# A change to a kernel

A Trainium2 kernel in raw Bass. Each change is traced through the code before it is run; then its result is given, and at the end why.

## The inputs

From the reference program:

~~~python
kernel_name = 'mk_gnn_ffn_d4_gnn_r32_202eb6'
~~~

The reference program's inputs, by name, type and shape:

~~~text
x: float32 [3125, 256]
src: int32 [50000]
dst: int32 [50000]
L0_gnn_W: float32 [256, 256]
L0_gnn_att_src: float32 [4, 64]
L0_gnn_att_dst: float32 [4, 64]
L0_gnn_bias: float32 [256]
L0_ffn_router_w: float32 [8, 256]
L0_ffn_w1: float32 [8, 256, 256]
L0_ffn_b1: float32 [8, 256]
L0_ffn_w2: float32 [8, 256, 256]
L0_ffn_b2: float32 [8, 256]
L1_gnn_W1: float32 [256, 256]
L1_gnn_a1_src: float32 [4, 64]
L1_gnn_a1_dst: float32 [4, 64]
L1_gnn_W2: float32 [256, 256]
L1_gnn_a2_src: float32 [1, 256]
L1_gnn_a2_dst: float32 [1, 256]
L1_ffn_U_i: float32 [256, 256]
L1_ffn_V_i: float32 [256, 256]
L1_ffn_b_i: float32 [256]
L1_ffn_U_f: float32 [256, 256]
L1_ffn_V_f: float32 [256, 256]
L1_ffn_b_f: float32 [256]
L1_ffn_U_c: float32 [256, 256]
L1_ffn_V_c: float32 [256, 256]
L1_ffn_b_c: float32 [256]
L1_ffn_U_o: float32 [256, 256]
L1_ffn_V_o: float32 [256, 256]
L1_ffn_b_o: float32 [256]
L2_gnn_W1: float32 [256, 256]
L2_gnn_b1: float32 [256]
L2_gnn_W2: float32 [256, 256]
L2_gnn_b2: float32 [256]
L2_gnn_W3: float32 [256, 256]
L2_gnn_b3: float32 [256]
L2_ffn_Wr: float32 [256, 8]
L2_ffn_br: float32 [8]
L2_ffn_ln_g: float32 [8, 256]
L2_ffn_ln_b: float32 [8, 256]
L2_ffn_W1: float32 [8, 256, 1024]
L2_ffn_b1: float32 [8, 1024]
L2_ffn_W2: float32 [8, 1024, 256]
L2_ffn_b2: float32 [8, 256]
L3_gnn_W: float32 [256, 256]
L3_ffn_Wg: float32 [256, 8]
L3_ffn_bg: float32 [8]
L3_ffn_W1: float32 [8, 256, 512]
L3_ffn_b1: float32 [8, 512]
L3_ffn_W2: float32 [8, 512, 256]
L3_ffn_b2: float32 [8, 256]
~~~

## The kernel

This version passes the check below. Parts that the changes do not touch are left out, as marked.

~~~python
import concourse.bass as bass
from concourse import mybir
from contextlib import ExitStack, contextmanager
N, E, D = 3125, 50000, 256
P, T = 125, 25
HUGE = 1.0e30
CAP = 3.0e38
TOL = 2.0 ** -18
EPS = 1e-5
W, FOLD, ROWE = 17, 782, 3070
SLOTS = 56
ROWS, LINE, LIST = 4 * W, 32 * 5, 96 * 5
# ... lines 13 to 18 left out
class Sig:
    def __init__(self, sem):
        self.sem, self.count, self.base = sem, 0, 0
    def by(self, k=1, times=1):
        self.count += k * times
        return self.sem, k
    def at(self, n):
        return self.sem, self.base + n
    def now(self):
        return self.sem, self.count
class Bodies:
    def __init__(self, block):
        self.block, self.given = block, set()
    def body(self, name, of, fn):
        self.given.add(name)
        return of(fn)
    def tensor(self, fn):
        return self.body("tensor", self.block.tensor, fn)
    def vector(self, fn):
        return self.body("vector", self.block.vector, fn)
    def scalar(self, fn):
        return self.body("scalar", self.block.scalar, fn)
    def gpsimd(self, fn):
        return self.body("gpsimd", self.block.gpsimd, fn)
    def sync(self, fn):
        return self.body("sync", self.block.sync, fn)
    def fill(self):
        for name, of in (("tensor", self.tensor), ("vector", self.vector), ("scalar", self.scalar),
                         ("gpsimd", self.gpsimd), ("sync", self.sync)):
            if name not in self.given:
                of(lambda e: e.nop())
class Core:
    def __init__(self, nc, a):
# ... lines 52 to 68 stand in the diff
        return [self.sig(f"{name}{i}", "_soft") for i in range(n)]
    @contextmanager
    def block(self):
        with self.nc.Block() as block:
            bodies = Bodies(block)
            yield bodies
            bodies.fill()
    def sigs(self, name, n):
        return [self.sig(f"{name}{i}") for i in range(n)]
    def sb(self, ctx, shape, dt=f32):
        self.tensors += 1
        return ctx.enter_context(self.nc.sbuf_tensor(f"sb{self.tensors}", shape, dt))
    def bank(self, i, n=512, rows=128):
        return self.PS[0:rows, i, 0:n]
def broadcast_row(ap, parts):
    return ap.unsqueeze(0).broadcast_to([parts, ap.shape[0]])
def two_starts(e, out, src, sig):
    for lo, hi in ((0, 112), (112, P)):
        e.dma_start(out[lo:hi], src[lo:hi]).then_inc(*sig.by(16))
def indirect(ap):
    return bass.IndirectOffsetOnAxis(ap, 0)
def iota(e, out, pattern, base=0, up=0):
    return e.iota(out, pattern, base=base, channel_multiplier=up, allow_small_or_imprecise_dtypes=True)
class LayerNorm:
    def __init__(self, k, ctx, src, dst, tag="ln", loaded=None):
        self.loaded = loaded
        self.src, self.dst, self.k = src, dst, k
        self.st, self.mv, self.rs = k.sb(ctx, [P, T, 6]), k.sb(ctx, [P, T, 2]), k.sb(ctx, [P, T, 2])
        self.stats, self.root, self.normed = k.sig(tag + "_stats"), k.sig(tag + "_root"), k.sig(tag + "_normed")
    def vector(self, e):
        for t in range(T):
            if self.loaded is not None and t % 5 == 0:
# ... lines 101 to 113 left out
    def scalar(self, e):
        e.wait_ge(*self.stats.at(2))
        e.activation(self.rs[:, :, 0], self.mv[:, :, 1], ACT.Sqrt,
                     bias=self.k.epsc[0:P, :]).then_inc(*self.root.by())
# ... lines 118 to 126 left out
    def scalar_tile(self, e, t):
        e.wait_ge(*self.stats.at(3 * t + 2))
        e.activation(self.rs[:, t, 0:1], self.mv[:, t, 1:2], ACT.Sqrt,
                     bias=self.k.epsc[0:P, :]).then_inc(*self.root.by())
class Transposed:
# ... lines 132 to 135 left out
    def tensor(self, e):
        k = self.k
        for n in range(14):
            g, h = n // 2, n % 2
            if self.normed is not None:
# ... lines 141 to 189 left out
class SmallGemm:
# ... lines 191 to 193 left out
    def tensor(self, e):
        k, n = self.k, self.n
        self.turned.wait(e, 6)
        if self.free is not None:
# ... lines 198 to 215 left out
class EdgeTable:
    def __init__(self, k, c):
# ... lines 218 to 222 left out
        self.over = [k.sb(c, [P, 400]) for _ in range(3)]
# ... lines 224 to 294 left out
    def vector_first(self, e):
        vs, rec, sf, over = self.vs, self.rec, self.sf, self.over
# ... lines 297 to 317 left out
        for x in range(3):
            e.tensor_scalar(over[x][:, :], sf[:, :], float(FOLD * (x + 1)), None, ALU.is_ge).then_inc(*vs.by())
        for x in range(3):
            e.wait_ge(*vs.now())
            e.scalar_tensor_tensor(sf[:, :], over[x][:, :], -float(FOLD), sf[:, :], ALU.mult,
# ... lines 323 to 326 left out
        e.tensor_scalar(sf[:, :], over[0][:, :], 63.0, 1.0, ALU.mult, ALU.add).then_inc(*vs.by())
        e.wait_ge(*vs.now())
        e.scalar_tensor_tensor(sf[:, :], over[1][:, :], 4032.0, sf[:, :], ALU.mult, ALU.add).then_inc(*vs.by())
        e.wait_ge(*vs.now())
        e.scalar_tensor_tensor(rec[:, :, 2], over[2][:, :], 258048.0, sf[:, :], ALU.mult,
                               ALU.add).then_inc(*self.rec_set.by())
    def vector_second(self, e):
        vs, over = self.vs, self.over
# ... lines 335 to 345 left out
        e.tensor_tensor(over[0][:, :], self.next1[:, :], self.de[:, :], ALU.is_lt)
        e.tensor_tensor(over[1][:, :], self.next63[:, :], self.de[:, :], ALU.is_equal).then_inc(*vs.by())
        e.wait_ge(*vs.now())
        for x in range(2):
            e.tensor_reduce(self.bad[:, x:x + 1], over[x][:, :], AX.X, ALU.max).then_inc(*self.tallied.by())
# ... lines 351 to 381 left out
class Adjacency:
# ... lines 383 to 437 left out
    def scalar_fields(self, e, t):
# ... lines 439 to 451 left out
        e.activation(self.mask[:, :], self.A[:, 0:N], ACT.Relu, bias=self.huge[:, 0:1],
# ... lines 453 to 499 left out
def inverse_roots(k):
    nc = k.nc
    with ExitStack() as ctx:
        tmp = k.sb(ctx, [P, T, 3])
        vs, summed, rooted = k.sig("vstep"), k.sig("deg_ready"), k.sig("deg_rooted")
        with k.block() as block:
            @block.vector
            def _(e):
                e.tensor_scalar(tmp[:, :, 0], k.deg[:, :], 1.0, None, ALU.add)
                e.tensor_scalar(tmp[:, :, 1], k.deg[:, :], 1.0, None, ALU.max)
                e.tensor_scalar(tmp[:, :, 2], k.deg[:, :], 0.0, None, ALU.is_gt).then_inc(*summed.by())
                e.wait_ge(*rooted.at(1))
                e.reciprocal(k.dis0[:, :], tmp[:, :, 0])
                e.reciprocal(tmp[:, :, 1], tmp[:, :, 1]).then_inc(*vs.by())
                e.wait_ge(*vs.now())
                e.tensor_tensor(k.dis1[:, :], tmp[:, :, 1], tmp[:, :, 2], ALU.mult)
            @block.scalar
            def _(e):
                e.wait_ge(*summed.at(1))
                e.activation(tmp[:, :, 0:2], tmp[:, :, 0:2], ACT.Sqrt).then_inc(*rooted.by())
class Heads:
    def __init__(self, k, ctx, turned, WT, WN, AB, H, C, HA, SD):
        self.k, self.turned, self.H, self.C, self.HA, self.SD = k, turned, H, C, HA, SD
# ... lines 523 to 534 left out
    def ones(self):
        return self.HA[:, :, 0:self.terms].rearrange("p t (h c) -> p t h c", c=self.C + 1)
# ... lines 537 to 567 left out
    def scalar(self, e):
        k = self.k
        e.wait_ge(*self.ones_set.at(1))
        for i, ts in enumerate(PAIRS):
# ... lines 572 to 576 left out
            e.activation(self.HA[:, ts[0]:ts[0] + n, self.terms:self.terms + 2 * self.H],
                         k.PS[0:P, b:b + n, D:self.n], ACT.Copy).then_inc(*self.out.by())
    def vector(self, e):
        e.wait_ge(*self.out.at(13))
        e.tensor_copy(self.SD[:, :, :], self.HA[:, :, self.terms:self.terms + 2 * self.H]).then_inc(
            *self.terms_out.by())
class ToTable:
    def __init__(self, k, heads):
        self.k, self.heads, self.out = k, heads, k.sig("table_out")
    def sync(self, e):
        h = self.heads
        rows = self.k.HR.rearrange("(t p) c -> p t c", p=P)
        for i0, i1 in ((0, 4), (4, 7), (7, 10), (10, 12), (12, 13)):
            t0, t1 = 2 * i0, min(2 * i1, T)
            e.wait_ge(*h.out.at(i1))
            two_starts(e, rows[:, t0:t1, :], h.HA[:, t0:t1, 0:h.terms + h.H], self.out)
    def sync_end(self, e):
        e.wait_ge(*self.out.now())
def by_edges(k, HA, SD, loops, close, odd):
    nc = k.nc
    with ExitStack() as ctx:
# ... lines 598 to 633 left out
        close.signals(k)
        with k.block() as block:
# ... lines 636 to 693 left out
            def _(e):
# ... lines 695 to 703 left out
                def maxima(b):
                    ll, ds = k.PS[0:P, 4, 0:LIST].rearrange("p (e c) -> p e c", c=5), dms[b % 2]
                    d, s4 = SD[:, b, 4:8], SD[:, b, 0:4]
# ... lines 707 to 795 left out
                def sums(b):
                    s = k.PS[0:P, 6, 0:260].rearrange("p (h c) -> p h c", c=65)
                    e.wait_ge(*summed.at(b + 1))
                    if loops:
                        e.wait_ge(*self_exp.at(b + 1))
                        e.tensor_tensor(acc[:, :, :], HA[:, b, 0:260].rearrange("p (h c) -> p h c", c=65),
# ... lines 802 to 809 left out
                    close.vector_first(e, b, acc)
# ... lines 811 to 819 left out
                for i in range(T + 4):
# ... lines 821 to 830 left out
                    if 0 <= i - 3 < T:
                        close.vector_second(e, i - 3)
# ... lines 833 to 846 left out
            def _(e):
                for i in range(T + 4):
# ... lines 849 to 852 left out
                    if 0 <= i - 3 < T:
                        close.scalar(e, i - 3)
# ... lines 855 to 881 left out
            def _(e):
# ... lines 883 to 902 left out
                def turn(u, times, first=False):
                    e.wait_ge(dt_token.sem, 1).then_inc(dt_token.sem, -1)
                    for g in range(5):
                        if g >= 2 or (g == 0 and not first):
# ... lines 907 to 937 left out
                turn(0, 1, first=True)
# ... lines 939 to 960 left out
class CloseFirst:
    def __init__(self, k, ctx, bias):
        self.k, self.bias = k, bias
        self.rec, self.o, self.o2 = (k.sb(ctx, [P, 4, n]) for n in (1, 64, 64))
    def signals(self, k):
        self.vs, self.o_made, self.low_made, self.low_exp = (
            k.sig(s) for s in ("vstep", "o_made", "low_made", "low_exp"))
    def vector_first(self, e, b, acc):
# ... lines 969 to 976 left out
        e.tensor_tensor(o[:, :, :], o[:, :, :], self.bias[:, :].rearrange("p (h c) -> p h c", c=64),
# ... lines 978 to 983 left out
    def vector_second(self, e, b):
        x = self.k.X[:, b, :].rearrange("p (h c) -> p h c", c=64)
        e.wait_ge(*self.low_exp.at(b + 1))
        e.scalar_tensor_tensor(self.o[:, :, :], self.o[:, :, :], 0.0, self.o2[:, :, :], ALU.max,
                               ALU.add).then_inc(*self.vs.by())
        e.wait_ge(*self.vs.now())
        e.scalar_tensor_tensor(x, self.o[:, :, :], -1.0, x, ALU.add, ALU.add).then_inc(*self.vs.by())
class CloseSecond:
    def __init__(self, k, ctx, H1):
        self.H1, self.rec = H1, k.sb(ctx, [P, 4, 1])
    def signals(self, k):
        self.vs = k.sig("vstep")
    def vector_first(self, e, b, acc):
        vs, rec = self.vs, self.rec
        x = self.H1[:, b, :].rearrange("p (h c) -> p h c", c=64)
        e.tensor_scalar(rec[:, :, :], acc[:, :, 64:65], 1e-16, None, ALU.add).then_inc(*vs.by())
        e.wait_ge(*vs.now())
        e.reciprocal(rec[:, :, :], rec[:, :, :]).then_inc(*vs.by())
        e.wait_ge(*vs.now())
        e.tensor_tensor(x, acc[:, :, 0:64], rec[:, :, :].broadcast_to([P, 4, 64]), ALU.mult).then_inc(*vs.by())
        e.wait_ge(*vs.now())
        e.tensor_scalar(x, x, 0.0, None, ALU.max).then_inc(*vs.by())
    def scalar(self, e, b):
        pass
    def vector_second(self, e, b):
        pass
SETS = [range(0, 7), range(7, 13), range(13, 19), range(19, 25)]
class Counts:
    SLOTS = [0, 7, 0, 7]
# ... lines 1013 to 1019 stand in the diff
    def of(self, x, j):
        return self.ADS[:, self.SLOTS[x]:self.SLOTS[x] + len(SETS[x]), j * P:j * P + P]
    def sync(self, e):
        for x in range(2):
            self.load(e, x, self.early)
def dense_attention(k, counts, HA, SD, H1):
    nc = k.nc
    with ExitStack() as ctx:
        M, c1, c2, s2, s8, sc = (k.sb(ctx, [P, T]) for _ in range(6))
        s, d = SD[:, :, 0], SD[:, :, 1]
        flat = H1[:, :, :].rearrange("p t d -> p (t d)")
        SR, R1 = flat[:, 0:N], flat[:, N:2 * N]
        R2 = [k.sb(ctx, [P, 7 * P]) for _ in range(2)]
        negs = [k.sb(ctx, [P, N], bf16) for _ in range(3)]
        work = [k.sb(ctx, [P, 7 * P]) for _ in range(7)]
        rec = k.sb(ctx, [P, 7])
        units = [(x, j) for x in range(4) for j in range(T)]
        rows = [(v, g) for v in range(2) for g in GROUPS]
        halves = [(x, ts) for x in range(4) for ts in (SETS[x][0:4], SETS[x][4:])]
        ads_in, neg_in, neg_used = k.sigs("ads_in", 2), k.sigs("neg_in", 3), k.sig("neg_used")
        vs, terms_set, max_set = k.sig("vstep"), k.sig("terms_set"), k.sig("max_set")
        rows_full, rows_read, half_full, half_read = (
            k.sig(x) for x in ("rows_full", "rows_read", "half_full", "half_read"))
        relued, added, exped, masked = (k.sig(x) for x in ("relued", "added", "exped", "masked"))
        multiplied, sums_read = k.sig("multiplied"), k.sig("tiles_out")
        def span(x):
            return SETS[x][0] * P, len(SETS[x]) * P
        with k.block() as block:
            @block.sync
            def _(e):
# ... lines 1050 to 1056 left out
                counts.load(e, 2, ads_in[0])
                load_masks(range(16, 22))
                e.wait_ge(*masked.at(2 * T))
                counts.load(e, 3, ads_in[1])
                load_masks(range(22, T))
            @block.tensor
            def _(e):
# ... lines 1064 to 1076 left out
                for n, (v, ts) in enumerate(rows):
                    if n >= 8:
                        e.wait_ge(*rows_read.at(n - 7))
                    for x, t in enumerate(ts):
                        m = e.matmul(k.PS[0:P, n % 8, x * P:x * P + P], (sc, c1)[v][:, t:t + 1].broadcast_to([P, P]),
# ... lines 1082 to 1086 left out
                for u, (x, j) in enumerate(units):
# ... lines 1088 to 1092 left out
                    for n in range(len(SETS[x])):
                        if j == 0 and x > 0:
                            e.wait_ge(*sums_read.at(SETS[x - 1][0] + n + 1))
                        m = e.matmul(k.PS[0:P, n, 0:257], work[u % 7][:, n * P:n * P + P], HA[:, j, 0:257],
# ... lines 1097 to 1099 left out
            def _(e):
# ... lines 1101 to 1110 left out
                for u in range(len(units) + 3):
                    if u < len(units):
# ... lines 1113 to 1123 left out
                        e.activation(work[u % 7][:, 0:n], R1[:, lo:lo + n], ACT.Relu,
                                     bias=s8[:, j:j + 1]).then_inc(*relued.by())
                    if u >= 3:
# ... lines 1127 to 1130 left out
                        e.activation(w[:, 0:n], w[:, 0:n], ACT.Exp, bias=s2[:, j:j + 1]).then_inc(*exped.by())
            @block.vector
            def _(e):
# ... lines 1134 to 1138 left out
                def maxima_terms(x):
                    lo, hi = SETS[x][0], SETS[x][-1] + 1
                    m, c, dx = M[:, lo:hi], c2[:, lo:hi], SD[:, lo:hi, 1]
# ... lines 1142 to 1159 left out
                e.tensor_scalar(c1[:, :], d, 0.8, None, ALU.mult)
# ... lines 1161 to 1166 left out
                for u in range(len(units) + 3):
# ... lines 1168 to 1177 left out
                    if u >= 3:
# ... lines 1179 to 1182 left out
                        if u == 3:
                            e.wait_ge(*counts.early.now())
# ... lines 1185 to 1187 left out
                        e.scalar_tensor_tensor(v, v, CAP, counts.of(x, j), ALU.min, ALU.mult).then_inc(*masked.by())
# ... lines 1189 to 1195 left out
class AnyOrder:
    def __init__(self, k, ctx):
        self.k, nc = k, k.nc
        self.step, self.landed, self.slow = k.slow[0], k.slow[1 + k.unlisted % 3], k.slow
        k.unlisted += 1
# ... lines 1201 to 1279 left out
    def attention(self, ctx, H, C, HA, SD, loops, acc):
# ... lines 1281 to 1285 left out
        with k.block() as block:
            @block.vector
            def _(e):
                if loops:
                    e.tensor_copy(M[:, :, :], SD[:, :, 0:H])
# ... lines 1291 to 1324 left out
        d = SD[:, :, H:2 * H]
        with k.block() as block:
            @block.vector
            def _(e):
# ... lines 1329 to 1335 left out
                e.tensor_tensor(own[:, :, :], SD[:, :, 0:H], d, ALU.add).then_inc(step, 1)
# ... lines 1337 to 1352 left out
        with k.block() as block:
            @block.vector
            def _(e):
                for t in range(T):
                    out = acc[:, t, :].rearrange("p (h c) -> p h c", c=wide)
                    if loops:
                        e.tensor_tensor(out, HA[:, t, 0:H * wide].rearrange("p (h c) -> p h c", c=wide), own[:, t, :].unsqueeze(2).broadcast_to([P, H, wide]),
                                        ALU.mult)
                    else:
                        e.memset(out, 0.0)
        self.clear()
        with nc.Fori(0, 400) as i:
            self.chunk(i, True, True)
            with k.block() as block:
                @block.vector
                def _(e):
                    e.tensor_tensor(lg[:, :], self.hg[:, 260:260 + H], self.dm[:, 0:H], ALU.add).then_inc(step, 1)
                    e.wait_ge(step, 1)
                    e.scalar_tensor_tensor(lg[:, :], lg[:, :], 0.2, lg[:, :], ALU.mult, ALU.max).then_inc(step, 1)
                    e.wait_ge(step, 2)
                    e.tensor_tensor(lg[:, :], lg[:, :], self.dm[:, H:2 * H], ALU.subtract)
            with k.block() as block:
                @block.scalar
                def _(e):
                    e.activation(lg[:, :], lg[:, :], ACT.Exp)
            with k.block() as block:
                @block.vector
                def _(e):
                    v = self.hg[:, 0:H * wide].rearrange("p (h c) -> p h c", c=wide)
                    e.tensor_tensor(v, v, lg[:, :].unsqueeze(2).broadcast_to([P, H, wide]), ALU.mult)
# ... lines 1383 to 1399 stand in the diff
        def any_order():
            with ExitStack() as c:
                acc = k.sb(c, [P, T, 260])
                slow = AnyOrder(k, c)
                slow.degrees(k.deg)
                slow.attention(c, 4, 64, HA, SD, True, acc)
                close.signals(k)
                close_all(k, close, acc)
        either(k, lambda: by_edges(k, HA, SD, True, close, 0), any_order)
def close_all(k, close, acc):
    with k.block() as block:
        @block.vector
        def _(e):
            for t in range(T):
                close.vector_first(e, t, acc[:, t, :].rearrange("p (h c) -> p h c", c=65))
                close.vector_second(e, t)
        @block.scalar
        def _(e):
            for t in range(T):
                close.scalar(e, t)
def attention_layer_two(k, SD, H1):
    with ExitStack() as ctx:
        close = CloseSecond(k, ctx, H1)
        def any_order():
            with ExitStack() as c:
                acc = k.sb(c, [P, T, 260])
                slow, none = AnyOrder(k, c), k.sb(c, [P, N], f16)
                slow.attention(c, 4, 64, None, SD, False, acc)
                with k.block() as block:
                    @block.gpsimd
                    def _(e):
                        e.memset(none[:, :], 0.0)
                with k.block() as block:
                    @block.sync
                    def _(e):
                        for x in range(2):
                            for t in SETS[x]:
                                e.dma_start(k.ADJ16[t], none[:, :]).then_inc(slow.landed, 16)
                        e.wait_ge(slow.landed, 16 * 13)
                slow.clear()
                close.signals(k)
                close_all(k, close, acc)
        either(k, lambda: by_edges(k, None, SD, False, close, 1), any_order)
def attention_layer_three(k, counts, HB, SD, H1):
    def any_order():
        with ExitStack() as c:
            flat = counts.flat[:, 0:2 * T * 257].bitcast(f32)
            acc = flat[:, 0:T * 257].rearrange("p (t c) -> p t c", c=257)
            rec, o = k.sb(c, [P, T, 1]), k.sb(c, [P, D])
            slow = AnyOrder(k, c)
            with k.block() as block:
                @block.sync
                def _(e):
                    e.wait_ge(*counts.early.now())
                    rows = k.HR.rearrange("(t p) c -> p t c", p=P)
                    e.dma_start(rows[:, :, 0:257], HB[:, :, 0:257]).then_inc(slow.landed, 16)
                    e.dma_start(rows[:, :, 260:261], SD[:, :, 0:1],
                                allow_slow_non_contiguous=True).then_inc(slow.landed, 16)
                    e.wait_ge(slow.landed, 32)
            slow.clear()
            slow.attention(c, 1, 256, HB, SD, False, acc)
            with k.block() as block:
                @block.vector
                def _(e):
                    e.tensor_scalar(rec[:, :, :], acc[:, :, 256:257], 1e-16, None, ALU.add).then_inc(slow.step, 1)
                    e.wait_ge(slow.step, 1)
                    e.reciprocal(rec[:, :, :], rec[:, :, :]).then_inc(slow.step, 1)
                    for t in range(T):
                        e.wait_ge(slow.step, 2 + 2 * t)
                        e.tensor_tensor(o[:, :], acc[:, t, 0:256], rec[:, t, :].broadcast_to([P, D]),
                                        ALU.mult).then_inc(slow.step, 1)
                        e.wait_ge(slow.step, 3 + 2 * t)
                        e.tensor_tensor(k.X[:, t, :], k.X[:, t, :], o[:, :], ALU.add).then_inc(slow.step, 1)
            slow.clear()
    either(k, lambda: dense_attention(k, counts, HB, SD, H1), any_order)
def gat_stage(k, bias, src, WT, WN, AB, H, C, HA, SD, counts=None):
    first = bias is not None
    nc, a = k.nc, k.a
    with ExitStack() as c:
        XT = k.sb(c, [128, 2, N])
        norm = None
        if src is None:
            XN = k.sb(c, [P, T, D])
            x_in, bias_in = k.sigs("x_in", 5), k.sig("bias_in")
            norm = LayerNorm(k, c, k.X, XN, loaded=x_in if first else None)
            src = XN
        turned = Transposed(k, src, XT, norm.normed if norm else None)
        heads = Heads(k, c, turned, a[WT], a[WN], a[AB], H, C, HA, SD)
        table = ToTable(k, heads) if H == 4 else None
        edges = EdgeTable(k, c) if first else None
        with k.block() as block:
            @block.sync
            def _(e):
                if first:
                    edges.sync(e)
                heads.sync(e)
                if counts:
                    counts.sync(e)
                if first:
# ... lines 1499 to 1502 left out
                    e.dma_start(bias[:, :], broadcast_row(a["L0_gnn_bias"], P)).then_inc(*bias_in.by(16))
                if first:
# ... lines 1505 to 1508 left out
                if first:
# ... lines 1510 to 1512 left out
            def _(e):
                heads.gpsimd(e)
                if first:
# ... lines 1516 to 1519 left out
            def _(e):
                if first:
# ... lines 1522 to 1529 left out
                if first:
# ... lines 1531 to 1542 left out
            def _(e):
                if first:
# ... lines 1545 to 1548 left out
                if first:
                    edges.vector_second(e)
                heads.vector(e)
                if first:
                    edges.vector_third(e)
    k.over()
L, NC = 25, 125
FREE = 9
def recurrence(k):
    nc = k.nc
    with ExitStack() as ctx:
        XG = k.sb(ctx, [128, L, 6, NC])
        HS = k.sb(ctx, [128, L, 2, NC])
        V = k.sb(ctx, [128, 2, 6, 128])
        gate_inputs(k, XG, V)
        k.over()
        state = Sweeps(k, ctx, XG, HS, V)
        state.run(FREE, False)
        more = nc.values_load(state.go_on[0:1, 0:1], min_val=0, max_val=1)
        nc.all_engine_barrier(sem_only=True)
        with nc.If(more == 1):
            with nc.Fori(0, 4):
                some = nc.values_load(state.go_on[0:1, 0:1], min_val=0, max_val=1)
                nc.all_engine_barrier(sem_only=True)
                with nc.If(some == 1):
                    with nc.Fori(0, (NC - FREE) // 4):
                        flag = nc.values_load(state.go_on[0:1, 0:1], min_val=0, max_val=1)
                        nc.all_engine_barrier(sem_only=True)
                        with nc.If(flag == 1):
                            state.run(1, True)
        recurrence_out(k, HS)
    k.over()
# ... lines 1581 to 1710 left out
def gate_inputs(k, XG, V):
    nc, a = k.nc, k.a
    with ExitStack() as c:
        XT = k.sb(c, [128, 2, N])
        U = k.sb(c, [128, 2, 6, 128])
        bg = k.sb(c, [128, 6])
        XN = k.sb(c, [P, T, D])
        norm = LayerNorm(k, c, k.X, XN)
        turned = Transposed(k, XN, XT, norm.normed)
# ... lines 1720 to 1727 left out
        with k.block() as block:
# ... lines 1729 to 1751 left out
            def _(e):
# ... lines 1753 to 1755 left out
                for n in range(0, len(items), 2):
                    out, src, bias = views(n)
                    e.wait_ge(*full.at(n + 1))
                    e.activation(out, src, ACT.Identity, bias=bias).then_inc(*biased[0].by())
            @block.vector
            def _(e):
# ... lines 1762 to 1764 left out
                for n in range(1, len(items), 2):
                    out, src, bias = views(n)
                    e.wait_ge(*full.at(n + 1))
                    e.tensor_scalar(out, src, bias, None, ALU.add).then_inc(*biased[1].by())
def recurrence_out(k, HS):
    nc = k.nc
    with ExitStack() as ctx:
# ... lines 1772 to 1801 left out
class Convolution:
    RING = 8
    def __init__(self, k, ctx, XN, weights, biases, dis, loops):
        self.k, self.weights, self.biases, self.dis, self.loops = k, weights, biases, dis, loops
        self.layers = n = len(weights)
        self.XN, self.HS, self.base = XN, k.sb(ctx, [P, T, D]), None
# ... lines 1808 to 1812 left out
        self.bias = [k.sb(ctx, [P, D]) for _ in biases]
# ... lines 1814 to 1818 left out
        self.norm = LayerNorm(k, ctx, k.X, self.XN)
        self.end = LayerNorm(k, ctx, k.X, self.XN, "end")
        self.ad_in = k.sigs("ad_in", self.RING)
        self.w_in, self.bias_in = k.sigs("w_in", n), k.sigs("bias_in", max(1, len(biases)))
        (self.turned, self.xt_out, self.multiplied, self.hs_out, self.topped, self.based, self.summed, self.finished,
         self.top_made, self.top_turned, self.top_spread, self.scale_made, self.halved, self.rest, self.vs) = (
# ... lines 1825 to 1827 left out
    def sync(self, e):
        for n, w in enumerate(self.weights):
            e.dma_start(self.w[n][:, :, :], w.rearrange("(k p) n -> p k n", p=128)).then_inc(*self.w_in[n].by(16))
        for n, b in enumerate(self.biases):
            e.dma_start(self.bias[n][:, :], broadcast_row(b, P)).then_inc(*self.bias_in[n].by(16))
# ... lines 1833 to 1836 left out
    def tensor_turn(self, e, u):
        k, t = self.k, u % T
        if u < T:
            e.wait_ge(*self.norm.normed.at(t + 1))
            src = self.XN[:, t, :]
# ... lines 1842 to 1866 left out
    def tensor_sums(self, e, v, js):
# ... lines 1868 to 1872 left out
        for j in js:
            if t == 0 and j % 5 == 0:
                e.wait_ge(*self.rest.at(5 * n + j // 5 + 1))
# ... lines 1876 to 1930 left out
    def vector_rows(self, e, u):
# ... lines 1932 to 1935 left out
        if self.loops:
# ... lines 1937 to 1940 left out
            b = e.scalar_tensor_tensor(self.base[:, t, :], self.HS[:, t, :], self.dis[:, t:t + 1], self.bias[n][:, :],
# ... lines 1942 to 1947 left out
    def vector_scale(self, e, n):
# ... lines 1949 to 1967 left out
        for x, t0 in enumerate(range(0, T, 5)):
            e.wait_ge(*self.halved.at(5 * n + x + 1))
            e.scalar_tensor_tensor(self.lo[:, t0:t0 + 5, :], self.HS[:, t0:t0 + 5, :], sc[:, 0:1],
                                   self.hi[:, t0:t0 + 5, :], ALU.mult, ALU.subtract).then_inc(*self.rest.by())
# ... lines 1972 to 2006 left out
class UnlistedConvolution:
# ... lines 2008 to 2010 left out
    def layer(self, W, dis, norm, bias, finish):
        k, HS = self.k, self.HS
        with ExitStack() as c:
# ... lines 2014 to 2017 left out
            with k.block() as block:
                @block.sync
                def _(e):
                    e.dma_start(w[:, :, :], W.rearrange("(k p) n -> p k n", p=128)).then_inc(*w_in.by(16))
                    if bias is not None:
                        e.dma_start(b[:, :], broadcast_row(bias, P)).then_inc(*bias_in.by(16))
# ... lines 2024 to 2044 left out
            k.over()
# ... lines 2046 to 2053 left out
            k.over()
def normalised(k, XN):
    with ExitStack() as c:
        norm = LayerNorm(k, c, k.X, XN)
# ... lines 2058 to 2060 left out
def convolutions(k, XN):
    nc, a = k.nc, k.a
    def listed():
        with ExitStack() as c:
            Convolution(k, c, XN, [a[f"L2_gnn_W{n}"] for n in (1, 2, 3)], [a[f"L2_gnn_b{n}"] for n in (1, 2, 3)], k.dis0,
                        True).run()
    def any_order():
        with ExitStack() as c:
            Y = k.sb(c, [P, T, D])
            conv = UnlistedConvolution(k, c, Y)
            for n in (1, 2, 3):
                def finish(e, ts, s, bias, vs):
                    t0, t1 = ts[0], ts[-1] + 1
                    y, hs = Y[:, t0:t1, :], conv.HS[:, t0:t1, :]
                    e.tensor_tensor(y, s, hs, ALU.add).then_inc(*vs.by())
                    e.wait_ge(*vs.now())
                    e.tensor_tensor(y, y, k.dis0[:, t0:t1].unsqueeze(2).broadcast_to([P, len(ts), D]),
                                    ALU.mult).then_inc(*vs.by())
                    e.wait_ge(*vs.now())
                    e.tensor_tensor(y, y, bias[:, :].unsqueeze(1).broadcast_to([P, len(ts), D]),
                                    ALU.add).then_inc(*vs.by())
                    e.wait_ge(*vs.now())
                    if n < 3:
                        e.tensor_scalar(y, y, 0.0, None, ALU.max).then_inc(*vs.by())
                    else:
                        e.tensor_tensor(k.X[:, t0:t1, :], k.X[:, t0:t1, :], y, ALU.add).then_inc(*vs.by())
                with ExitStack() as c1:
                    norm = LayerNorm(k, c1, k.X, Y) if n == 1 else None
                    conv.layer(a[f"L2_gnn_W{n}"], k.dis0, norm, a[f"L2_gnn_b{n}"], finish)
        normalised(k, XN)
    either(k, listed, any_order)
def last_convolution(k, XN):
    nc, a = k.nc, k.a
    def listed():
        with ExitStack() as c:
            Convolution(k, c, XN, [a["L3_gnn_W"]], [], k.dis1, False).run()
    def any_order():
        with ExitStack() as c:
            Y = k.sb(c, [P, T, D])
            conv, o = UnlistedConvolution(k, c, Y), k.sb(c, [P, 2, D])
            def finish(e, ts, s, bias, vs):
                t0, t1, y = ts[0], ts[-1] + 1, o[:, 0:len(ts), :]
                e.wait_ge(*vs.now())
                e.tensor_tensor(y, s, k.dis1[:, t0:t1].unsqueeze(2).broadcast_to([P, len(ts), D]),
                                ALU.mult).then_inc(*vs.by())
                e.wait_ge(*vs.now())
                e.tensor_tensor(k.X[:, t0:t1, :], k.X[:, t0:t1, :], y, ALU.add).then_inc(*vs.by())
            conv.layer(a["L3_gnn_W"], k.dis1, LayerNorm(k, c, k.X, Y), None, finish)
        normalised(k, XN)
    either(k, listed, any_order)
# ... lines 2111 to 2144 left out
class Routing:
    def __init__(self, k, ctx, turned, Wr, bias, norm, K):
        self.K = K
        self.k, self.Wr, self.bias, self.norm = k, Wr, bias, norm
# ... lines 2149 to 2155 left out
    def sync(self, e):
        e.dma_start(self.wr[:, :, :], self.Wr.rearrange("(k p) n -> p k n", p=128)).then_inc(*self.wr_in.by(16))
        if self.bias is not None:
            e.dma_start(self.br[:, :], broadcast_row(self.bias, P)).then_inc(*self.br_in.by(16))
# ... lines 2160 to 2163 left out
    def scalar(self, e):
        if self.norm is not None:
# ... lines 2166 to 2180 left out
    def vector(self, e):
# ... lines 2182 to 2186 left out
        if self.bias is not None:
# ... lines 2188 to 2192 left out
        if self.norm is not None:
# ... lines 2194 to 2209 left out
        if self.norm is not None:
# ... lines 2211 to 2215 left out
            if self.norm == "probs":
# ... lines 2217 to 2221 left out
class Placed:
    def __init__(self, k, ctx, keep, routing, XT):
# ... lines 2224 to 2231 left out
        self.number, self.spot, self.rest = k.sb(ctx, [P, 2 * T]), k.sb(ctx, [128, 128]), k.sb(ctx, [128, SLOTS])
        self.over, self.nt = k.sb(ctx, [128, 8, T]), k.sb(ctx, [128, 8])
# ... lines 2234 to 2242 left out
    def gpsimd(self, e):
# ... lines 2244 to 2251 left out
        iota(e, self.rest[:, :], [[128, SLOTS]], base=2 * N + P, up=1)
# ... lines 2253 to 2265 left out
    def vector(self, e):
# ... lines 2267 to 2281 left out
        e.tensor_tensor(self.over[:, :, :], run[:, T - 1, :].unsqueeze(2).broadcast_to([128, 8, T]),
# ... lines 2283 to 2285 left out
        e.tensor_reduce(self.bt[0][:, 1:9], self.over[:, :, :], AX.X, ALU.add)
# ... lines 2287 to 2343 left out
        e.tensor_tensor(none[:, :], none[:, :], self.rest[:, :], ALU.mult).then_inc(*vs.by())
# ... lines 2345 to 2349 left out
def experts(k, keep, room, hid, scale, out):
    nc = k.nc
    nh, nb, width = keep.nh, (hid + 511) // 512, keep.width
    with ExitStack() as ctx:
# ... lines 2354 to 2381 left out
        with k.block() as block:
            @block.sync
            def _(e):
# ... lines 2385 to 2390 left out
                if out is not None:
# ... lines 2392 to 2411 left out
            def _(e):
                keep.loaded(e)
                for i in range(SLOTS + 2):
# ... lines 2415 to 2434 left out
                    if 0 <= n < SLOTS:
                        if n == 0:
                            e.wait_ge(*keep.w2_in.at(128))
                        v = nc.values_load(
                            keep.expert[0:1, n:n + 1], engines=[mybir.EngineType.PE], min_val=0, max_val=7,
                            skip_runtime_bounds_check_because="a count of at most 7, by a minimum")
# ... lines 2441 to 2448 left out
            def _(e):
                keep.loaded(e)
                value = {}
                for i in range(SLOTS + 2):
                    n = i
                    if n < SLOTS:
                        value[n] = v = nc.values_load(
                            keep.expert[0:1, n:n + 1], engines=[mybir.EngineType.DVE], min_val=0, max_val=7,
                            skip_runtime_bounds_check_because="a count of at most 7, by a minimum")
# ... lines 2458 to 2477 left out
                    if 0 <= n < SLOTS:
                        v = value.pop(n)
# ... lines 2480 to 2493 left out
            def _(e):
                for n in range(SLOTS):
# ... lines 2496 to 2499 left out
                    for c in range(nh):
                        m = e.activation(hts[n % 2][:, c, :], hidden(n, c), ACT.Gelu, bias=cons[n % 4][:, c:c + 1])
                    m.then_inc(*h_out.by())
def mixture(k, XW, made, hid, W1, Wr, bias, norm, b2, CC, W2, residual, twice,
            out=None):
    nc, a = k.nc, k.a
    with ExitStack() as ctx:
        keep = Keep(k, ctx, hid, a[W1], a[W2], a[CC], twice)
        with ExitStack() as c:
            XN, XT = XW[0:P, :, :], keep.turned_rows(c)
            first = None if made else LayerNorm(k, c, k.X, XN)
            turned = Transposed(k, XN, XT, first.normed if first else None)
            second = LayerNorm(k, c, XN, XN, "ln2") if twice else None
            last = second if second else first
            routing = Routing(k, c, turned, a[Wr], a[bias] if bias else None, norm, keep.K)
            placed = Placed(k, c, keep, routing, XT)
            rows_out = k.sig("rows_out")
            with k.block() as block:
                @block.sync
                def _(e):
# ... lines 2520 to 2522 left out
                    for t0 in range(0, T, 5):
                        if last:
                            e.wait_ge(*last.normed.at(t0 + 5))
                        two_starts(e, rows[:, t0:t0 + 5, :], XN[:, t0:t0 + 5, :], rows_out)
                    e.wait_ge(*rows_out.now())
                @block.gpsimd
                def _(e):
                    routing.gpsimd(e)
                    placed.gpsimd(e)
                    if residual:
                        e.wait_ge(*first.normed.at(T))
                        e.tensor_tensor(k.X[:, :, :], k.X[:, :, :], XN[:, :, :], ALU.add)
# ... lines 2535 to 2540 left out
                def _(e):
                    if first:
                        first.scalar(e)
                    turned.scalar(e)
                    if second:
                        second.scalar(e)
                    routing.scalar(e)
                @block.vector
                def _(e):
                    if first:
                        first.vector(e)
                    turned.vector(e)
                    if second:
                        second.vector(e)
                    routing.vector(e)
                    e.wait_ge(*routing.vs.now())
                    placed.vector(e)
        k.over()
        experts(k, keep, XW, hid, twice, out)
        k.over()
def program(nc, a):
    k = Core(nc, a)
    with ExitStack() as top:
        k.ADJ16 = nc.dram_tensor("adj16", (T, P, N), f16).ap()
        k.NEG = nc.dram_tensor("neg", (T, P, N), bf16).ap()
        k.HR = nc.dram_tensor("features", (N, 264), f32).ap()
        k.DM = nc.dram_tensor("maxima", (N, 8), f32).ap()
        k.LIN = [nc.dram_tensor(f"edge_terms{i}", (ROWS * LINE + LIST - LINE,), f32).ap() for i in range(2)]
        k.PICK = nc.dram_tensor("row_picks", (ROWS, N), f32).ap()
        k.XR = nc.dram_tensor("rows_x", (N, D), f32).ap()
        k.YT = nc.dram_tensor("rows_y", (2 * N + P + SLOTS * 128, D), f32).ap()
# ... lines 2572 to 2577 stand in the diff
        k.ident, k.ones, k.epsc = k.sb(top, [128, 128]), k.sb(top, [128, 128]), k.sb(top, [128, 1])
        k.deg, k.dis0, k.dis1 = (k.sb(top, [P, T]) for _ in range(3))
        k.redo = k.sb(top, [1, 1], i32)
        k.at = k.sb(top, [128, T], i32)
# ... lines 2582 to 2620 stand in the diff
    out = {k: x[k] for k in (
        "x", "src", "dst", "L0_gnn_W", "L0_gnn_bias", "L0_ffn_w1", "L0_ffn_w2", "L0_ffn_b2",
        "L1_gnn_W1", "L1_gnn_W2", "L2_gnn_W1", "L2_gnn_b1", "L2_gnn_W2", "L2_gnn_b2", "L2_gnn_W3",
        "L2_gnn_b3", "L2_ffn_Wr", "L2_ffn_br", "L2_ffn_W1", "L2_ffn_W2", "L2_ffn_b2", "L3_gnn_W",
        "L3_ffn_Wg", "L3_ffn_bg", "L3_ffn_W1", "L3_ffn_W2", "L3_ffn_b2")}
    for k in ("i", "o", "c"):
        out[f"L1_ffn_U_{k}"] = x[f"L1_ffn_U_{k}"]
        out[f"L1_ffn_V_{k}"] = x[f"L1_ffn_V_{k}"]
        out[f"L1_ffn_b_{k}"] = np.ascontiguousarray(x[f"L1_ffn_b_{k}"].reshape(2, 128).T)
    for name, key in (("L0_gnn_WT", "L0_gnn_W"), ("L1_gnn_W1T", "L1_gnn_W1"), ("L1_gnn_W2T", "L1_gnn_W2"),
                      ("L0_ffn_router_wT", "L0_ffn_router_w")):
        out[name] = np.ascontiguousarray(x[key].T)
    for name, s, d in (("L0_gnn_AB", "L0_gnn_att_src", "L0_gnn_att_dst"),
                       ("L1_gnn_AB1", "L1_gnn_a1_src", "L1_gnn_a1_dst"),
                       ("L1_gnn_AB2", "L1_gnn_a2_src", "L1_gnn_a2_dst")):
        h, c = x[s].shape
        block = np.zeros((256, 2 * h), x[s].dtype)
        for i in range(h):
            block[i * c:(i + 1) * c, i] = x[s][i]
            block[i * c:(i + 1) * c, h + i] = x[d][i]
        out[name] = block
    for name, keys in (("L0_ffn_C", ("L0_ffn_b1",)), ("L2_ffn_C", ("L2_ffn_b1", "L2_ffn_ln_g", "L2_ffn_ln_b")),
                       ("L3_ffn_C", ("L3_ffn_b1",))):
        parts = [x[k].reshape(8, -1, 128).transpose(0, 2, 1) for k in keys]
        both = np.concatenate(parts, axis=2)
        out[name] = np.ascontiguousarray(both.reshape(8 * 128, both.shape[2]))
    return out
def kernel(**inputs):
    import concourse.bacc as _bacc
# ... lines 2650 to 2653 left out
    for name, v in laid_out(inputs).items():
        arrays[f"in_{name}"] = v
        args[name] = nc.dram_tensor(f"in_{name}", v.shape, _mybir.dt.from_np(v.dtype), kind="ExternalInput").ap()
    args["out"] = nc.dram_tensor("out_0", (3125, 256), _mybir.dt.float32, kind="ExternalOutput").ap()
# ... lines 2658 to 2660 left out
~~~

## The check

Each version is built for the chip and then run in the instruction-level simulator with its race detector on. The run must end, and the outputs must be finite and agree with the reference within bounds. A version can fail by a data race, a semaphore race, a deadlock, NaN or inf, wrong values, a read of memory that it has not written, or a refusal by the build. The simulator fills memory that was never written with NaN and refuses most reads of bytes that still belong to an earlier tile.

## Change 1, to the kernel above

~~~diff
--- before.py
+++ after.py
@@ -52,17 +52,17 @@
         self.nc, self.a = nc, a
         self.signals, self.spare, self.tensors, self.way = {}, {}, 0, "main"
     def sig(self, name, kind=""):
-        key = self.way + kind, name
+        key = kind, name
         if key not in self.signals:
-            spare = self.spare.setdefault(self.way + kind, [])
-            self.signals[key] = spare.pop() if spare else Sig(self.nc.alloc_semaphore(f"{self.way}{kind}_{name}"))
+            spare = self.spare.setdefault(kind, [])
+            self.signals[key] = spare.pop() if spare else Sig(self.nc.alloc_semaphore(f"main{kind}_{name}"))
         s = self.signals[key]
         s.base = s.count
         return s
     def over(self):
         for kind in ("", "_soft", "_token"):
-            for key in [x for x in self.signals if x[0] == self.way + kind]:
-                self.spare.setdefault(self.way + kind, []).append(self.signals.pop(key))
+            for key in [x for x in self.signals if x[0] == kind]:
+                self.spare.setdefault(kind, []).append(self.signals.pop(key))
     def token(self, name):
         return self.sig(name, "_token")
     def softs(self, name, n):
@@ -1013,7 +1013,7 @@
     def __init__(self, k, ctx):
         self.k, self.flat = k, k.sb(ctx, [P, 13 * N + 1], f16)
         self.ADS = self.flat[:, 0:13 * N].rearrange("p (n c) -> p n c", c=N)
-        self.early = Sig(k.nc.alloc_semaphore("counts_early"))
+        self.early, k.early.count = k.early, 0
     def load(self, e, x, sig):
         for n, t in enumerate(SETS[x]):
             two_starts(e, self.ADS[:, self.SLOTS[x] + n, :], self.k.ADJ16[t], sig)
@@ -1383,17 +1383,19 @@
             self.add_chunk(acc, self.hg[:, 0:H * wide], H * wide)
             self.clear()
 def either(k, listed, any_order):
-    nc = k.nc
-    for value, fn in ((0, listed), (1, any_order)):
-        if fn is None:
-            continue
+    (listed if k.way == "listed" else any_order)()
+    k.over()
+def both_ways(k, rest):
+    nc, counts = k.nc, {s: s.count for spare in k.spare.values() for s in spare}
+    for value, way in ((0, "listed"), (1, "unlisted")):
+        for s in (s for spare in k.spare.values() for s in spare):
+            s.count = counts.get(s, 0)
         flag = nc.values_load(k.redo[0:1, 0:1], min_val=0, max_val=1)
         nc.all_engine_barrier(sem_only=True)
         with nc.If(flag == value):
-            k.way = ("listed", "unlisted")[value]
-            fn()
+            k.way = way
+            rest()
             k.over()
-            k.way = "main"
 def attention_layer_one(k, HA, SD, bias):
     with ExitStack() as ctx:
         close = CloseFirst(k, ctx, bias)
@@ -2572,6 +2574,7 @@
         k.EP = nc.dram_tensor("table", (ROWE, W * 4), f32).ap()
         k.loop = [nc.alloc_semaphore(s) for s in ("gated", "acted", "stepped")]
         k.slow = [nc.alloc_semaphore(s) for s in ("slow_step", "slow_landed0", "slow_landed1", "slow_landed2")]
+        k.early = Sig(nc.alloc_semaphore("counts_early"))
         k.unlisted = 0
         k.PS = top.enter_context(nc.psum_tensor("ps", [128, 8, 512], f32))
         k.X = k.sb(top, [P, T, D])
@@ -2582,39 +2585,45 @@
         k.lists = k.sb(top, [P, T])
         constants(k)
         k.over()
+        def first(c):
+            return k.sb(c, [P, T, 268]), k.sb(c, [P, T, 8]), k.sb(c, [P, D])
+        def rest():
+            with ExitStack() as c:
+                HA, SD, bias = first(c)
+                attention_layer_one(k, HA, SD, bias)
+            inverse_roots(k)
+            k.over()
+            with ExitStack() as c:
+                mixture(k, k.sb(c, [128, T, D]), False, 256, "L0_ffn_w1", "L0_ffn_router_wT", None, "probs",
+                        "L0_ffn_b2", "L0_ffn_C", "L0_ffn_w2", True, False)
+            with ExitStack() as c0:
+                H1 = k.sb(c0, [P, T, D])
+                with ExitStack() as c:
+                    SD = k.sb(c, [P, T, 8])
+                    with ExitStack() as c1:
+                        HA = k.sb(c1, [P, T, 268])
+                        gat_stage(k, None, None, "L1_gnn_W1T", "L1_gnn_W1", "L1_gnn_AB1", 4, 64, HA, SD)
+                    attention_layer_two(k, SD, H1)
+                with ExitStack() as c:
+                    HB, SD = k.sb(c, [P, T, 259]), k.sb(c, [P, T, 2])
+                    counts = Counts(k, c)
+                    gat_stage(k, None, H1, "L1_gnn_W2T", "L1_gnn_W2", "L1_gnn_AB2", 1, 256, HB, SD, counts)
+                    attention_layer_three(k, counts, HB, SD, H1)
+            recurrence(k)
+            with ExitStack() as c:
+                XN = k.sb(c, [128, T, D])
+                convolutions(k, XN[0:P, :, :])
+                mixture(k, XN, True, 1024, "L2_ffn_W1", "L2_ffn_Wr", "L2_ffn_br", "plain", "L2_ffn_b2", "L2_ffn_C",
+                        "L2_ffn_W2", False, True)
+            with ExitStack() as c:
+                XN = k.sb(c, [128, T, D])
+                last_convolution(k, XN[0:P, :, :])
+                mixture(k, XN, True, 512, "L3_ffn_W1", "L3_ffn_Wg", "L3_ffn_bg", None, "L3_ffn_b2", "L3_ffn_C",
+                        "L3_ffn_W2", False, False, a["out"])
         with ExitStack() as c:
-            HA, SD, bias = k.sb(c, [P, T, 268]), k.sb(c, [P, T, 8]), k.sb(c, [P, D])
+            HA, SD, bias = first(c)
             gat_stage(k, bias, None, "L0_gnn_WT", "L0_gnn_W", "L0_gnn_AB", 4, 64, HA, SD)
-            attention_layer_one(k, HA, SD, bias)
-        inverse_roots(k)
-        k.over()
-        with ExitStack() as c:
-            mixture(k, k.sb(c, [128, T, D]), False, 256, "L0_ffn_w1", "L0_ffn_router_wT", None, "probs", "L0_ffn_b2",
-                    "L0_ffn_C", "L0_ffn_w2", True, False)
-        with ExitStack() as c0:
-            H1 = k.sb(c0, [P, T, D])
-            with ExitStack() as c:
-                SD = k.sb(c, [P, T, 8])
-                with ExitStack() as c1:
-                    HA = k.sb(c1, [P, T, 268])
-                    gat_stage(k, None, None, "L1_gnn_W1T", "L1_gnn_W1", "L1_gnn_AB1", 4, 64, HA, SD)
-                attention_layer_two(k, SD, H1)
-            with ExitStack() as c:
-                HB, SD = k.sb(c, [P, T, 259]), k.sb(c, [P, T, 2])
-                counts = Counts(k, c)
-                gat_stage(k, None, H1, "L1_gnn_W2T", "L1_gnn_W2", "L1_gnn_AB2", 1, 256, HB, SD, counts)
-                attention_layer_three(k, counts, HB, SD, H1)
-        recurrence(k)
-        with ExitStack() as c:
-            XN = k.sb(c, [128, T, D])
-            convolutions(k, XN[0:P, :, :])
-            mixture(k, XN, True, 1024, "L2_ffn_W1", "L2_ffn_Wr", "L2_ffn_br", "plain", "L2_ffn_b2", "L2_ffn_C",
-                    "L2_ffn_W2", False, True)
-        with ExitStack() as c:
-            XN = k.sb(c, [128, T, D])
-            last_convolution(k, XN[0:P, :, :])
-            mixture(k, XN, True, 512, "L3_ffn_W1", "L3_ffn_Wg", "L3_ffn_bg", None, "L3_ffn_b2", "L3_ffn_C",
-                    "L3_ffn_W2", False, False, a["out"])
+        both_ways(k, rest)
 def laid_out(inputs):
     import numpy as np
     x = {k: np.ascontiguousarray(v) for k, v in inputs.items()}
~~~

### Trace

1. The hunks, in order.
- `Core.sig`, `Core.over`: signal keys and spare pools lose the `self.way` prefix; one pool per kind ("", "_soft", "_token") serves both ways.
- `Counts.__init__`: `early` becomes the shared `k.early`, with its Python count set to 0.
- `either` now picks a function at build time by `k.way`; the new `both_ways` restores the spare counts, loads `k.redo`, and traces `rest()` under `nc.If(flag == value)` for values 0 and 1.
- `program`: allocates `k.early` once.
- `program`: `first(c)` allocates HA [125,25,268], SD [125,25,8], bias [125,256]. It is called once around `gat_stage` and again inside `rest()`. Everything after the first `gat_stage` moves into `rest`.

2. Signal keys. Can a name now collide across ways or kinds? The key is `(kind, name)` and `over` tests `x[0] == kind` by equality, so "" does not match "_soft". `either` calls `k.over()` after the chosen function, and `gat_stage` ends with `k.over()`. Every signal is therefore in a spare pool when `both_ways` starts. A reused `Sig` keeps its count, and `s.base = s.count` makes `at(n)` relative to it. Semaphore names: `main{kind}_{name}` is only allocated when the pool is empty. A name such as `vstep` could be allocated twice if its first semaphore was handed to another name. The passing code had this possibility through the same pop, and how `alloc_semaphore` treats a repeated name is not printed. The merge lowers the number of semaphores from three pools to one, so the limit is further away.

3. Count restore in `both_ways`. Only one branch runs, so each must start from the hardware values left by the first `gat_stage`.
- `counts` records each spare `Sig` before either trace. Take a semaphore at 48.
- Way "listed": `s.count = counts.get(s, 0)` gives 48. The trace raises it to, say, 900 and allocates new semaphores.
- `k.over()` inside the `If` returns all of them to the pools.
- Way "unlisted": the old one returns to 48, and the new ones get 0.
On the chip, with `flag == 1`, branch 0 was skipped, so 48 and 0 are the true values. With `flag == 0`, branch 1 is skipped and its counts are unused. `Sig` has no `__eq__`, so the dictionary goes by identity. The arithmetic holds on both paths.

4. Shared pool across the former `If` boundary. Previously `by_edges` drew from a "listed" pool untouched by main code. Now it pops semaphores that `gat_stage` used. Can a late increment from the stage meet a wait of the next block? The waits are absolute (`base + n`) and every increment was counted by `by`. A DMA increment never waited for could still be in flight at reuse. `ToTable.sync_end` waits `self.out.now()`, and `counts.early` is outside the pools. The other DMA waits in `gat_stage` are in lines left out. The removed `nc.all_engine_barrier(sem_only=True)` per `either` also goes; consecutive blocks then meet as `gat_stage` and `recurrence` already do, through the end of `nc.Block`, whose ordering is not printed. No printed line shows an unwaited DMA increment on a pooled semaphore.

5. `k.early`. In each trace `Counts` sets the count to 0. `counts.sync` loads sets 0 and 1: 7 + 6 = 13 tiles, two starts of 16 each, 416 in all. `dense_attention` waits `counts.early.now()` = 416 at `u == 3`; the unlisted form waits 416 at the head of its sync body. The semaphore is untouched before the branch, so it starts at 0 in whichever way runs. This closes.

6. `k.unlisted` and `k.slow`. `AnyOrder` is built only in the second trace, in the same order as before: `landed` cycles through `slow[1]`, `slow[2]`, `slow[3]`. `k.loop` is used by both traced copies of `recurrence`, and one copy executes. `k.redo` is now read twice in a row with one whole program between; its writer is in lines left out, and the passing code read it after the same first `gat_stage`.

7. Nesting. `recurrence` with its `nc.If`, `nc.Fori` and `values_load` now sits inside an outer `nc.If`, one level deeper, and the program after layer 0 is emitted twice. Register use rises. The Trainium skill does not say how many registers a nest may hold, so a refusal here is possible and not shown.

8. HA, SD and bias. Who writes the tensors that `attention_layer_one` reads?
- `gat_stage` receives the tensors of the first `first(c)`. `k.sb` names them from `self.tensors`: call them `sbN`, `sbN+1`, `sbN+2`.
- Writers in the printed lines: `Heads.scalar` has `e.activation(self.HA[:, ts[0]:ts[0] + n, ...` , `Heads.vector` has `e.tensor_copy(self.SD[:, :, :], self.HA[...])`, and sync has `e.dma_start(bias[:, :], broadcast_row(a["L0_gnn_bias"], P))`.
- The `with ExitStack() as c:` then closes before `both_ways(k, rest)`, and the three tensors are released.
- `rest()` calls `first(c)` again. `self.tensors += 1` gives three new names, well past `sbN+2`.
- `attention_layer_one(k, HA, SD, bias)` passes them on with no writer in between.
The shapes and the order are equal: 25·268·4 = 26,800 bytes, 25·8·4 = 800 bytes and 1,024 bytes per partition. No allocation lies between the release and the second call in `program` or `both_ways`. The new tensors are thus meant to land on the same bytes, which hold the right numbers but were written under the earlier names.

9. Following the first reads. In way "listed", `by_edges` reads them without writing:
- `maxima(0)`: `d, s4 = SD[:, b, 4:8], SD[:, b, 0:4]`.
- `sums(0)` with `loops` true: `e.tensor_tensor(acc[:, :, :], HA[:, b, 0:260]...`.
- `CloseFirst.vector_first`: `self.bias[:, :].rearrange(...)`.
In way "unlisted", `attention` starts with `e.tensor_copy(M[:, :, :], SD[:, :, 0:H])` under `if loops:`. No printed line in either way writes SD, HA or bias; they are inputs of this layer. If the addresses coincide, the bytes were last written as the released tensors, and the simulator refuses a read of bytes that belong to an earlier tile. If the addresses differ, the bytes are unwritten or belong to the stage's scratch tensors, and the read is equally of memory the new tensor never wrote. Both cases fail at the first SD or HA read, on every schedule and for either value of `k.redo`.

10. The remaining stages in `rest()`. H1, the layer 1 SD, HA, HB and XN are allocated, written and read inside one scope, as in the removed lines, with equal arguments. `attention_layer_two` passes HA as `None` and reads SD, whose scope `c` is still open. SBUF use per scope is unchanged, since each trace frees its tensors before the next. `k.X`, `k.deg`, `k.dis0`, `k.dis1` live in `top` and keep their names across the branch.

11. Weighing. The semaphore bookkeeping of steps 2 to 6 is consistent on both paths, with only unprinted waits left open. A build refusal from nesting or doubled code (step 7) would come first in time but rests on nothing printed. The reallocation in steps 8 and 9 is certain: the first attention layer reads SD, HA and bias under names that nothing wrote, early in the branch and before any later stage could race. The forecast is a refused read of bytes that still belong to the earlier tiles.

Verdict before the run: it reads memory that it has not written, or goes out of bounds (chance of passing: 17 in 100).

### Result

The version read memory that it had not written, or went out of bounds.

~~~text
RuntimeError: Attempt to read data for sbuf tensor sb75 (id: 80) accessed memory that's potentially conflicting with
  - sb12 (line 80, 
~~~

## Trying a fix

Step 8 of the trace found this fault, and step 9 its reads. The message's `sb75` (id: 80) is the reading tensor, likely from `rest()`'s `first(c)`; `sb12` is the conflicting one, likely from the call around `gat_stage`. Its "line 80" belongs to `sb12`; the rest is cut.

~~~diff
--- before.py
+++ after.py
@@ -51,5 +51,5 @@
     def __init__(self, nc, a):
         self.nc, self.a = nc, a
-        self.signals, self.spare, self.tensors, self.way = {}, {}, 0, "main"
+        self.signals, self.spare, self.tensors, self.way, self.left = {}, {}, 0, "main", {}
     def sig(self, name, kind=""):
         key = kind, name
@@ -1387,6 +1387,7 @@
     k.over()
 def both_ways(k, rest):
-    nc, counts = k.nc, {s: s.count for spare in k.spare.values() for s in spare}
+    nc, before = k.nc, {s: s.count for spare in k.spare.values() for s in spare}
     for value, way in ((0, "listed"), (1, "unlisted")):
+        counts = k.left.get(way, before)
         for s in (s for spare in k.spare.values() for s in spare):
             s.count = counts.get(s, 0)
@@ -1397,4 +1398,5 @@
             rest()
             k.over()
+        k.left[way] = {s: s.count for spare in k.spare.values() for s in spare}
 def attention_layer_one(k, HA, SD, bias):
     with ExitStack() as ctx:
@@ -2586,10 +2588,5 @@
         constants(k)
         k.over()
-        def first(c):
-            return k.sb(c, [P, T, 268]), k.sb(c, [P, T, 8]), k.sb(c, [P, D])
         def rest():
-            with ExitStack() as c:
-                HA, SD, bias = first(c)
-                attention_layer_one(k, HA, SD, bias)
             inverse_roots(k)
             k.over()
@@ -2622,6 +2619,7 @@
                         "L3_ffn_W2", False, False, a["out"])
         with ExitStack() as c:
-            HA, SD, bias = first(c)
+            HA, SD, bias = k.sb(c, [P, T, 268]), k.sb(c, [P, T, 8]), k.sb(c, [P, D])
             gat_stage(k, bias, None, "L0_gnn_WT", "L0_gnn_W", "L0_gnn_AB", 4, 64, HA, SD)
+            both_ways(k, lambda: attention_layer_one(k, HA, SD, bias))
         both_ways(k, rest)
 def laid_out(inputs):
~~~

Layer one now reads the tensors that `gat_stage` wrote, in their own scope, so their 28,624 bytes per partition are free again for the later stages. The branch is taken twice; `k.left` gives the second `both_ways` each way's own final counts, with 0 for semaphores only the other way used. Open risks are a token left above 0 in a merged pool, a late increment on a reused semaphore, and a later fault in `rest()` that the first one hid. Chance of passing: 73 in 100.

The patched version passed the check.

The run confirms that a shared scope for writer and reader removes the refused read, a cure; the patched version was not run on a chip. One run takes one value of `flag`, so the other way's code and its `k.left` counts were not executed, and no run tested `k.left` alone. Given up is the single branch: `both_ways` is called twice, which adds a pair of `values_load` reads and barriers. No printed line shows another such reallocation. The try's words on `k.left` need one correction: only a semaphore that the other way newly allocated starts from 0, while one that was spare before the branch and that only the other way used keeps its count from before the branch.

## Why change 1 failed

A tensor owns what was written through it: by the message, the simulator refuses a read of bytes that conflict with another tensor's. Equal shapes, order or addresses do not hand the contents on. Before the change, `gat_stage` and `attention_layer_one` stood in one `with ExitStack() as c:` and took the same HA, SD and bias, so the reader held the tensors that had been written.

On a chip the values would be right only if each new tensor landed exactly on its predecessor's bytes. Equal shapes and order suggest that, but the printed code does not show the allocator's placement; not run.

The trace in hindsight. Steps 8 and 9 decided it and hold; step 9's claim for either value of `k.redo` was run for one value only. The recounts hold: 13 tiles × 2 × 16 = 416; 26,800, 800 and 1,024 bytes.

The result settles step 7: the build accepted the nesting and the doubled program, and the patched version keeps both. It also built with the semaphore names of step 2, though no run shows whether one repeats. Step 3's restore is right for one `both_ways`. A second call needs each way's own final counts, which `k.left` keeps, since otherwise "listed" would start from counts that the skipped trace or the first stage left in Python. The patched version leaves step 5's `k.early` as it was. Steps 4 and 6 rested on left-out lines. Step 4 is also too wide where it says that the waits are absolute and that `by` counted every increment: `e.wait_ge(dt_token.sem, 1).then_inc(dt_token.sem, -1)` waits for 1 whatever the base, and `by` does not count its decrement, so a token must be back at 0 before it is reused. In step 4, the pool that `by_edges` shares with the stage is kept, and the run met no race on the way it took. Equal addresses in step 8 remain a guess.

To carry over. When a refactor moves a reader into another scope, check that it still receives the tensor object that was written. A second allocation of the same shape is a new tensor, and the simulator refuses most reads of it that come before any write through it, even where the old bytes lie beneath it.
